# A change to a kernel

A Trainium2 kernel in raw Bass. Each change is traced through the code before it is run; then its result is given, and at the end why.

## The inputs

The reference program's inputs, by name, type and shape:

~~~text
L0_attn_x: float32 [2, 2048, 256]
L0_attn_Wq: float32 [256, 2048]
L0_attn_Wk: float32 [256, 2048]
L0_attn_Wv: float32 [256, 2048]
L0_attn_Wo: float32 [2048, 256]
L0_attn_betas: float32 [1, 16, 1, 128]
L0_ffn_gate_w: float32 [32, 256]
L0_ffn_gate_bias: float32 [32]
L0_ffn_w1: float32 [32, 256, 128]
L0_ffn_w2: float32 [32, 128, 256]
L0_ffn_w3: float32 [32, 256, 128]
L0_ffn_shared_gate: float32 [256, 256]
L0_ffn_shared_up: float32 [256, 256]
L0_ffn_shared_down: float32 [256, 256]
~~~

## The kernel

This version passes the check below. Parts that the changes do not touch are left out, as marked.

~~~python
import math
import concourse.bass as bass
from concourse import mybir
from contextlib import ExitStack
fp32 = mybir.dt.float32
fp32r = mybir.dt.float32r
u32 = mybir.dt.uint32
i32 = mybir.dt.int32
ALU = mybir.AluOpType
ACT = mybir.ActivationFunctionType
AX = mybir.AxisListType
B, S, D = 2, 2048, 256
H, DK = 16, 128
SEG = 64
BLK = 2 * SEG
NBLK = S // BLK
NC = D // 128
HG = 4
NG = H // HG
# ... lines 20 to 27 left out
CAP = 2 * (256 * TOPK // E)
# ... lines 29 to 44 left out
    def link(ins, alone=False):
# ... lines 46 to 51 left out
def layer(nc, ctx, io, scratch, out):
# ... lines 53 to 69 left out
    NT = NBLK * NG
# ... lines 71 to 88 left out
    with ExitStack() as first:
        w_hi, w_lo = (first.enter_context(nc.sbuf_tensor(name, [128, NG, 3, NC, HG * DK], fp32r))
                      for name in ("w_hi", "w_lo"))
    shared_place = sb("shared_place", [128, 2 * NG * 3 * NC * HG * DK])
    with ExitStack() as first:
        xt_hi, xt_lo = (first.enter_context(nc.sbuf_tensor(name, [128, NC, 2, BLK], fp32r))
                        for name in ("xt_hi", "xt_lo"))
        step_place = first.enter_context(nc.sbuf_tensor("step_place", [128, STEP_PLACE], fp32))
    expert_place = sb("expert_place", [128, STEP_PLACE + 2 * NC * 2 * BLK])
    w_land = shared_place[:, NG * 3 * NC * HG * DK:].rearrange(
        "p (g m c n) -> p g m c n", g=NG, m=3, c=NC)
# ... lines 100 to 115 left out
    first_picks = shared_place[:, NG * 3 * NC * HG * DK:NG * 3 * NC * HG * DK + PART]
    first_kept = shared_place[:, NG * 3 * NC * HG * DK + PART:NG * 3 * NC * HG * DK + PART + CAP]
# ... lines 118 to 207 left out
    names = ("w_hi_done w_lo_done bt_arrived bt_exp bt_ready bt_stored "
# ... lines 209 to 211 left out
             "q_mm k_mm v_mm s_mm kt_mm pt_mm numk_mm numq_mm upd_mm av_mm att_mm "
             "q_raw q_parts q_sig k_raw k_parts k_sig v_ready vb_ready vo_ready ksig_ready "
# ... lines 214 to 231 left out
    ROUNDS = CAP // 8
# ... lines 233 to 242 left out
    GATE_STEPS, PICK_STEP, STATS_STEPS, NEWTONS = 20, 15, 5, 3
    LN_STEPS = STATS_STEPS + 3 * NEWTONS
    def blocks(eng, body):
        for blk in range(NBLK):
# ... lines 247 to 249 left out
    def _(sp):
# ... lines 251 to 257 left out
        def load_betas(n):
            if n:
                sp.wait_ge(s["vb_ready"], 2 * n)
            g = n % NG
# ... lines 262 to 282 left out
        def load_picks():
            sp.wait_ge(s["pickv_stored"], 16 * B * (NBLK - 2))
            sp.wait_ge(s["v_mm"], 2 * (NT - NG + 1))
# ... lines 286 to 290 left out
        def body(blk, first, last):
            n = blk * NG
            if last:
                load_picks()
            load_betas(n + 1)
            if first:
                load_x(1)
                for g in range(2, NG):
# ... lines 299 to 315 left out
            if not first:
                store_columns(blk)
            if last:
                shared_loads()
            load_betas(n + 3)
            if not first:
                load_res(blk)
            if last:
                more_columns()
            if not last:
# ... lines 326 to 328 left out
            if not first:
                store_routing(blk)
                if not last:
# ... lines 332 to 389 left out
        def shared_loads():
            sp.wait_ge(s["v_mm"], 2 * (NT - NG + 2))
# ... lines 392 to 396 left out
        def more_columns():
            sp.wait_ge(s["v_mm"], 2 * (NT - NG + 3))
# ... lines 399 to 428 left out
            for b in range(B):
                sp.dma_start(yt[:, k * YB:(k + 1) * YB, b, :], y[:, k * YB:(k + 1) * YB, b, :]
                             ).then_inc(acc_arrived[k], 16)
        def store(lo, hi):
            for b in range(B):
                sp.dma_start(o[:, lo:hi, b, :], acc[:, lo:hi, b, :]).then_inc(s2["out_stored"], 16)
        for k in range(NK - 1):
            sp.wait_ge(s2["y_added"], k + 1)
            store(k * YB, (k + 1) * YB)
        sp.wait_ge(s2["y_added"], NK)
        store((NK - 1) * YB, NBLK - TG)
        for k in range(NBLK - TG, NBLK):
            sp.wait_ge(s2["acc_ready"], k + 1)
            store(k, k + 1)
        sp.wait_ge(s2["out_stored"], 16 * B * (NK + TG))
    @block.gpsimd
    def _(pool):
        nc.gpsimd.memset(ident[:, :], 0.0).then_inc(s["ident_ready"], 1)
        for i in range(2):
            nc.gpsimd.memset(by_piece[i][:, :], 0.0).then_inc(s["ident_ready"], 1)
        pool.wait_ge(s["ident_ready"], 3)
        nc.gpsimd.affine_select(out=ident[:, :], in_=ident[:, :], compare_op=ALU.not_equal,
                                fill=1.0, base=0, pattern=[[-1, 128]], channel_multiplier=1
                                ).then_inc(s["ident_ready"], 1)
        for i in range(2):
            nc.gpsimd.affine_select(out=by_piece[i][:, :], in_=by_piece[i][:, :],
                                    compare_op=ALU.not_equal, fill=1.0, base=-SEG * i,
                                    pattern=[[-SEG + 2 * SEG * i, 2], [-1, PIECES], [-PIECES, QR]],
                                    channel_multiplier=1).then_inc(s["ident_ready"], 1)
        nc.gpsimd.memset(mask[:, :], 0.0).then_inc(s["const_ready"], 1)
        pool.wait_ge(s["const_ready"], 1)
        for half in range(2):
            rows = ROWS[half]
            nc.gpsimd.affine_select(out=mask[rows, :], in_=mask[rows, :], compare_op=ALU.is_ge,
                                    fill=MASKED, base=0, pattern=[[-1, SEG]],
                                    channel_multiplier=1).then_inc(s["const_ready"], 1)
        pool.wait_ge(s["const_ready"], 3)
        for b in range(B):
            nc.gpsimd.iota(desc[b * E:(b + 1) * E, :], pattern=[[-1, BLK]], base=N - b * S,
                           channel_multiplier=0, allow_small_or_imprecise_dtypes=True
                           ).then_inc(s["desc_ready"], 1)
        def values_kept(n, seg):
            pool.wait_ge(s["v_ready"], 2 * n + seg + 1)
            pool.wait_ge(s["rows_arrived"], 16 * (n + 1))
            if n:
                pool.wait_ge(s["upd_mm"], 2 * (n - 1) + seg + 1)
            nc.gpsimd.tensor_tensor(dl[seg][:, :, 0:DK], val[:, seg, :, :], beta_rows[:, :, :],
# ... lines 476 to 482 stand in the diff
        pool.wait_ge(s["desc_ready"], B)
        nc.gpsimd.iota(junk[:, :], pattern=[[0, NB], [128, 2]], base=N, channel_multiplier=1,
                       allow_small_or_imprecise_dtypes=True).then_inc(s2["id_ready"], 1)
        nc.gpsimd.memset(first_half[:, :], 0.0).then_inc(s2["id_ready"], 1)
        pool.wait_ge(s2["id_ready"], 2)
        nc.gpsimd.memset(first_half[HALF[0], :], 1.0).then_inc(s2["id_ready"], 1)
        nc.gpsimd.iota(spare[:, :], pattern=[[1, CAP]], base=0, channel_multiplier=0,
                       allow_small_or_imprecise_dtypes=True).then_inc(s2["id_ready"], 1)
        pool.wait_ge(s2["id_ready"], 4)
        pool.wait_ge(s["zero_ready"], 2)
        for seg in range(2):
            values_kept(0, seg)
        for seg in range(2):
            values_attended(0, seg)
        def body(blk, first, last):
            for g in range(NG):
                n = blk * NG + g
                nxt = not (last and g == NG - 1)
                pool.wait_ge(s["s_max"], n + 1)
                nc.gpsimd.tensor_tensor(sm[:, :, :], sm[:, :, :],
                                        smx[:, :].unsqueeze(2).to_broadcast([128, T, SEG]),
                                        ALU.subtract).then_inc(s["s_shifted"], 1)
                pool.wait_ge(s["s_inv"], 2 * n + 2)
                nc.gpsimd.tensor_tensor(sm[:, :, :], sm[:, :, :],
                                        sinv[:, :].unsqueeze(2).to_broadcast([128, T, SEG]),
                                        ALU.mult).then_inc(s["p_ready"], 1)
                if nxt:
                    for seg in range(2):
                        values_kept(n + 1, seg)
                    for seg in range(2):
                        values_attended(n + 1, seg)
        blocks(pool, body)
        pool.wait_ge(s["gate_step"], GATE_STEPS * NBLK)
        last_rows = scratch["rows"][0:N, :].rearrange("(b n p) d -> n p b d", b=B, p=BLK)
        pool.dma_start(last_rows[NBLK - 1:NBLK].rearrange("n p b d -> p (n b) d"), xrow[:, :, :]
                       ).then_inc(s2["last_row_stored"], 16)
        pool.wait_ge(s["row_stored"], 16 * NBLK)
        pool.wait_ge(s2["last_row_stored"], 16)
        pool.wait_ge(s["zeroed"], 16 * (NBLK + 1))
        pool.wait_ge(s2["top_step"], 4 * ROUNDS + 3)
        pool.dma_start(scratch["toks"], idxf[:, 2, :]).then_inc(s2["toks_stored"], 16)
        def gather(p):
            if p >= RB:
                pool.wait_ge(s2["t_mm"], p - RB + 1)
                pool.wait_ge(s2["wc_ready"], (p - RB) // 2 + 1)
            pool.indirect_dma_start(
                out=rows_in[:, p % RB, :], out_offset=None, in_=scratch["rows"],
# ... lines 530 to 558 left out
    def _(act):
        act.dma_start(betas, io["betas"].rearrange("a h b d -> (a h b) d")
                      ).then_inc(s["bt_arrived"], 16)
        def split_hi(g, i):
            m = FIRST[i]
            act.wait_ge(w_arrived[m], 16 * (g + 1))
            nc.scalar.activation(w_hi[:, g, m, :, :].rearrange("p c n -> p (c n)"),
                                 w_land[:, g, m, :, :].rearrange("p c n -> p (c n)"), ACT.Copy
                                 ).then_inc(s["w_hi_done"], 1)
# ... lines 568 to 592 left out
        def values(n, seg):
            act.wait_ge(s["v_mm"], 2 * n + seg + 1)
            if n:
                act.wait_ge(s["vo_ready"], 2 * (n - 1) + seg + 1)
            nc.scalar.activation(val[:, seg, :, :].rearrange("p j d -> p (j d)"),
                                 seg_bank[seg][:, :], ACT.Copy).then_inc(s["v_ready"], 1)
# ... lines 599 to 604 left out
        def read_out(n, seg):
            act.wait_ge(s["rdq_ready"], 2 * n + seg + 1)
            act.wait_ge(s["rdk_ready"], 4 * n + 2 * seg + (2 if 2 * n + seg + 1 < 2 * NT else 1))
            to = am[0][:, n % 2] if seg == 0 else am[1][:, 0]
            for j in range(HG):
                if j == H3 and 2 * n + seg + 1 < 2 * NT:
                    act.wait_ge(s["dl_ready"], 2 * n + seg + 1)
                t, at = chain(1, j)
                r = HG + (j + 1) % HG
                ins = nc.scalar.activation(to[:, j, :], t[:, at:at + DK], ACT.Copy,
                                           scale=rd[:, seg, r:r + 1])
            ins.then_inc(s["am_ready"], 1)
        def attended(n, g, blk):
            if blk is not None:
                act.wait_ge(s["wo_used"], PIECES // WC * blk)
            for seg in range(2):
                act.wait_ge(s["att_mm"], 2 * n + seg + 1)
                rows = att[:, :, :].rearrange("p a (s g m) -> p a s g m", s=2, m=HG * QR)
                nc.scalar.activation(
                    rows[:, :, seg, g, :], seg_bank[seg][:, :].rearrange("p (a m) -> p a m", m=HG * QR),
                    ACT.Copy).then_inc(s["att_ready"], 1)
        xt_hi_part(1)
        for i in range(3):
            split_hi(0, i)
        act.wait_ge(s["bt_arrived"], 16)
        nc.scalar.activation(bt[0], betas, ACT.Exp, scale=-1.0).then_inc(s["bt_exp"], 1)
        for h in range(2):
            keys(0, h)
        act.wait_ge(s["gwt_mm"], 1)
        nc.scalar.activation(gwt[:, :, :], bank_s[:, 0:NC * E], ACT.Copy
                             ).then_inc(s["gwt_ready"], 1)
        for seg in range(2):
            values(0, seg)
        for h in range(2):
            queries(0, h)
        for i in range(3):
            split_hi(1, i)
        for h in range(2):
            key_rows(0, h)
        def body(blk, first, last):
            for g in range(NG):
                n = blk * NG + g
                nxt = not (last and g == NG - 1)
                read_out(n, 0)
                if nxt:
                    for h in range(2):
                        keys(n + 1, h)
                act.wait_ge(s["s_shifted"], n + 1)
                nc.scalar.activation(sm[:, :, :], sm[:, :, :], ACT.Exp, scale=KSCALE
                                     ).then_inc(s["s_exp"], 1)
                if not nxt:
                    shared_silu(0, 0)
                if n:
                    attended(n - 1, (g - 1) % NG, None if first or g == 0 else blk)
                if nxt:
                    for h in range(2):
                        queries(n + 1, h)
                if g == 1 and not first:
                    side_x1t(blk)
                if g == 2 and not last:
                    x_turn(blk + 2)
                read_out(n, 1)
                if nxt:
                    values(n + 1, 0)
                act.wait_ge(s["pt_mm"], n + 1)
                nc.scalar.activation(pt[:, :, :, :].rearrange("p j s q -> p (j s q)"),
                                     bank_s[:, :], ACT.Copy).then_inc(s["pt_ready"], 1)
                if nxt:
                    values(n + 1, 1)
                if first and g + 2 < NG:
                    for i in range(3):
                        split_hi(g + 2, i)
                if g == 1 and not first:
                    logits_exp(blk)
                if g == 2 and not last:
                    act.wait_ge(s["v_mm"], 2 * (n + 2))
                    xt_hi_part(blk + 2)
                if nxt:
                    for h in range(2):
                        key_rows(n + 1, h)
        def logits_exp(blk):
            act.wait_ge(s["lg_mm"], blk)
            nc.scalar.activation(eg[:, :, :], bank_a[:, 0:B * E], ACT.Exp, scale=-1.0
                                 ).then_inc(s["lg_exp"], 1)
        def side_x1t(blk):
            act.wait_ge(s["x1t_mm"], blk)
            nc.scalar.activation(turned[:, :], bank_v[:, :], ACT.Copy).then_inc(s["x1t_ready"], 1)
        def shared_silu(g, fc):
            act.wait_ge(s2["g_mm"], FC * g + fc + 1)
            if g:
                act.wait_ge(s2["sh_ready"], FC * (g - 1) + fc + 1)
            nc.scalar.activation(sil[:, fc, :], bank_g[fc][:, :], ACT.Silu
                                 ).then_inc(s2["sil_ready"], 1)
        blocks(act, body)
        attended(NT - 1, NG - 1, None)
        for part in (0, 2):
            ins = nc.scalar.activation(merge[:, :, part, CAP:128],
                                       ident[:, CAP:128].unsqueeze(1).to_broadcast([128, MB, CAP]),
                                       ACT.Copy)
        ins.then_inc(s2["ident_kept"], 1)
        shared_silu(0, 1)
        side_x1t(NBLK)
        logits_exp(NBLK)
        for g in range(1, FRONT):
            for fc in range(FC):
                shared_silu(g, fc)
        def columns(p):
            act.wait_ge(s2["t_mm"], p + 1)
            if p >= 2:
                act.wait_ge(s2["h_mm"], p - 1)
            nc.scalar.activation(rt[:, p % 2, :, :], bank_t[:, 0:NC * 128], ACT.Copy
                                 ).then_inc(s2["rt_ready"], 1)
        def silu(p):
            act.wait_ge(s2["h_mm"], p + 1)
            if p:
                act.wait_ge(s2["hh_ready"], p)
            nc.scalar.activation(hs[:, :], bank_h[p % 2][:, 0:F], ACT.Silu
                                 ).then_inc(s2["silu_ready"], 1)
        def hidden_columns(p):
            act.wait_ge(s2["ht_mm"], p + 1)
            if p:
                act.wait_ge(s2["y_mm"], p)
# ... lines 727 to 747 left out
    def _(dve):
        def split_lo(g, i):
            m = FIRST[i]
            dve.wait_ge(s["w_hi_done"], 3 * g + i + 1)
            nc.vector.tensor_tensor(w_lo[:, g, m, :, :].rearrange("p c n -> p (c n)"),
                                    w_land[:, g, m, :, :].rearrange("p c n -> p (c n)"),
                                    w_hi[:, g, m, :, :].rearrange("p c n -> p (c n)")
                                    .bitcast(fp32), ALU.subtract).then_inc(s["w_lo_done"], 1)
# ... lines 756 to 793 left out
            nc.vector.tensor_tensor(xt_lo[:, :, :, :].rearrange("p c s t -> p (c s t)"),
                                    bank_v[:, :] if count == 1 else x_cols,
                                    xt_hi[:, :, :, :].rearrange("p c s t -> p (c s t)")
                                    .bitcast(fp32), ALU.subtract).then_inc(s["xt_lo_ready"], 1)
        def sigma_q(n, h):
            dve.wait_ge(s["q_parts"], 2 * (2 * n + h + 1))
            t = sigq[:, n % 2, HB * h:HB * h + HB, :, :, :].rearrange("p j s b t -> p (j s b t)")
            nc.vector.scalar_tensor_tensor(out=t, in0=t, scalar=1.0, in1=bank_p[h][:, :],
                                           op0=ALU.min, op1=ALU.add).then_inc(s["q_sig"], 1)
        def sigma_k(n, h):
            dve.wait_ge(s["k_parts"], 2 * (2 * n + h + 1))
            t = sigk[:, n % 2, HB * h:HB * h + HB, :, :, :].rearrange("p j s b t -> p (j s b t)")
            nc.vector.scalar_tensor_tensor(out=t, in0=t, scalar=1.0, in1=bank_p[h][:, :],
                                           op0=ALU.min, op1=ALU.add).then_inc(s["k_sig"], 1)
        def delta(n, seg, more=True):
            dve.wait_ge(s["numk_mm"], 2 * n + seg + 1)
            if more:
                nc.vector.reciprocal(rd[:, seg, 0:H3], chain_k[:, DK:DK + (H3 - 1) * ZC + 1:ZC]
                                     ).then_inc(s["rdk_ready"], 1)
            nc.vector.reciprocal(rd[:, seg, H3:H3 + 2], chain_3[:, DK:DK + ZC + 1:ZC]
                                 ).then_inc(s["rdk_ready"], 1)
            dve.wait_ge(s["numq_mm"], 2 * n + seg + 1)
            nc.vector.reciprocal(rd[:, seg, H3 + 2:2 * HG], chain_q[:, DK:DK + (H3 - 1) * ZC + 1:ZC]
                                 ).then_inc(s["rdq_ready"], 1)
            if not more:
                return
            dve.wait_ge(s["rdk_ready"], 4 * n + 2 * seg + 2)
            dve.wait_ge(s["vb_ready"], 2 * n + seg + 1)
            dve.wait_ge(s["vo_ready"], 2 * n + seg + 1)
            for j in range(HG):
                t, at = chain(0, j)
                ins = nc.vector.scalar_tensor_tensor(
                    out=dl[seg][:, j, 0:DK], in0=t[:, at:at + DK], scalar=rd[:, seg, j:j + 1],
                    in1=dl[seg][:, j, 0:DK], op0=ALU.mult, op1=ALU.subtract)
            ins.then_inc(s["dl_ready"], 1)
        def state_last(n, g, seg):
            dve.wait_ge(s["upd_mm"], 2 * n + seg + 1)
            for b in range(B):
                m = mem[:, HG * g + H3, b, :]
                ins = nc.vector.tensor_tensor(m, m, change(b, H3), ALU.subtract)
            ins.then_inc(s["mem3_ready"], 1)
        def state(n, g, seg):
            dve.wait_ge(s["upd_mm"], 2 * n + seg + 1)
            for b in range(B):
                m = mem[:, HG * g:HG * g + H3, b, :]
                ins = nc.vector.tensor_tensor(
                    m, m, (chain_k, chain_q)[b][:, 0:H3 * ZC].rearrange("p (j z) -> p j z", j=H3),
# ... lines 841 to 848 stand in the diff
                                        ).then_inc(s["att_summed"], 1)
        def residual(blk):
            dve.wait_ge(s["wo_used"], PIECES // WC * blk)
            dve.wait_ge(s["x1_stored"], 16 * blk)
            dve.wait_ge(s["xres_arrived"], 16 * blk)
            nc.vector.tensor_tensor(x1.rearrange("p b d -> p (b d)"), bank_v[:, :], turned[:, :],
                                    ALU.add).then_inc(s["x1_ready"], 1)
        def x1_stats(blk):
            dve.wait_ge(s["x1_ready"], blk)
            norm_stats(ln_x1, x1, "ln2_step", (blk - 1) * LN_STEPS)
        def x1_newton(blk, first_round, rounds):
            norm_newton(ln_x1, rounds, "ln2_step",
                        (blk - 1) * LN_STEPS + STATS_STEPS + 3 * first_round)
        def x1_apply(blk):
            dve.wait_ge(s["row_stored"], 16 * blk)
            norm_apply(ln_x1, xrow, x1, "x1_normed")
        def gate_link(blk, before):
            return link_on(dve, s["gate_step"], (blk - 1) * GATE_STEPS + before, s["dve_noted"])
        def gate_scores(blk):
            dve.wait_ge(s["lg_exp"], blk)
            link, v = gate_link(blk, 0), nc.vector
            link(v.tensor_scalar_add(eg[:, :, :], eg[:, :, :], 1.0))
            link(v.reciprocal(score[:, :, :], eg[:, :, :]))
            link(v.tensor_tensor(scb[:, :, :], score[:, :, :], gbias[:, :, :], ALU.add), True)
        def gate_group_sums(blk):
            link, v = gate_link(blk, 3), nc.vector
            for b in range(B):
                for i in range(GR):
                    ins = v.max(g8[:, b, i, :], scb[:, b, GE * i:GE * i + GE])
            link(ins)
            link(v.tensor_tensor(gsx[:, :, 0:GR], g8[:, :, :, 0], g8[:, :, :, 1], ALU.add), True)
        def gate_groups(blk):
            link, v = gate_link(blk, 5), nc.vector
            for b in range(B):
                ins = v.max(gtop[:, b, :], gsx[:, b, :])
            link(ins)
            link(v.tensor_copy(glist[:, :, 0:2], gtop[:, :, 0:2]), True)
            for b in range(B):
                ins = v.match_replace(out=grp[:, b, :], in_to_replace=glist[:, b, :],
                                      in_values=gsx[:, b, :], imm_value=BIG)
            link(ins)
            link(v.tensor_scalar(gm[:, :, :], grp[:, :, 0:GR], BIG, None, ALU.is_equal))
        def gate_best(blk):
            link, v = gate_link(blk, 9), nc.vector
            link(v.tensor_tensor(tmpa[:, :, :].rearrange("p b (g e) -> p b g e", g=GR),
# ... lines 894 to 899 stand in the diff
            link(v.tensor_copy(tlist[:, :, 0:TOPK], ttop[:, :, 0:TOPK]), True)
        def gate_picks(blk):
            link, v = gate_link(blk, 13), nc.vector
            for b in range(B):
                ins = v.match_replace(out=trp[:, b, :], in_to_replace=tlist[:, b, :],
                                      in_values=tmpx[:, b, :], imm_value=BIG)
            link(ins)
            link(v.tensor_scalar(pick[:, :, :], trp[:, :, 0:E], BIG, None, ALU.is_equal))
        def gate_weights(blk):
            link, v = gate_link(blk, PICK_STEP), nc.vector
            link(v.tensor_tensor(wsel[:, :, :], score[:, :, :], pick[:, :, :], ALU.mult))
            link(v.tensor_reduce(wsum[:, 0, :], wsel[:, :, :], axis=AX.X, op=ALU.add))
            link(v.tensor_scalar_add(wsum[:, 1, :], wsum[:, 0, :], 1e-20))
            link(v.reciprocal(wsum[:, 2, :], wsum[:, 1, :]))
            for b in range(B):
                ins = v.tensor_scalar(xrow[:, b, D:ROW], wsel[:, b, :], wsum[:, 2, b:b + 1], 2.0,
                                      ALU.mult, ALU.mult)
            link(ins)
        def picks(blk):
            dve.wait_ge(s["pickt_mm"], blk)
            dve.wait_ge(s["desc_ready"], B + blk - 1)
            if blk >= NBLK - 1:
                to = mid[:, 4 * CAP:] if blk < NBLK else last_picks[:, CAP:]
                for b in range(B):
                    e = slice(b * E, (b + 1) * E)
                    ins = nc.vector.tensor_tensor(to[:, b * BLK:(b + 1) * BLK], bank_a[e, 0:BLK],
                                                  desc[e, :], ALU.mult)
                ins.then_inc(s["pickv_ready"], 1)
            else:
                dve.wait_ge(s["pickv_stored"], 16 * B * (blk - 1))
                nc.vector.tensor_tensor(pickv, bank_a[0:B * E, 0:BLK],
                                        desc[:, :], ALU.mult).then_inc(s["pickv_ready"], 1)
            if blk < NBLK:
                dve.wait_ge(s["pickv_ready"], blk + 1)
                nc.vector.tensor_scalar_add(desc[:, :], desc[:, :], -float(BLK)
                                            ).then_inc(s["desc_ready"], 1)
        def first_earliest(k):
            dve.wait_ge(s["list_step"], k) if k else dve.wait_ge(s["picks_arrived"], 16 * 4)
            kept = first_kept[:, k // 2 * 8:k // 2 * 8 + 8]
            ins = (nc.vector.max(kept, first_picks) if k % 2 == 0 else
                   nc.vector.match_replace(out=first_picks, in_to_replace=kept,
                                           in_values=first_picks, imm_value=-1.0))
            ins.then_inc(s["list_step"], 1)
        done_rounds = [0]
        def earliest(count):
            for _ in range(count):
                first_earliest(done_rounds[0])
                done_rounds[0] += 1
# ... lines 948 to 951 left out
        x_newton(1, 0, NEWTONS)
        x_apply()
        xt_lo_part(1)
        for i in range(3):
            split_lo(0, i)
        dve.wait_ge(s["bt_exp"], 1)
        link = link_on(dve, s["bt_ready"], 0)
# ... lines 959 to 961 left out
        nc.vector.memset(mem[:, :, :, DK:ZC], 1.0 / DK)
        for seg in range(2):
            nc.vector.memset(dl[seg][:, :, DK:ZC], -1.0)
        nc.vector.memset(gsx[:, :, :], SENT)
        nc.vector.memset(glist[:, :, :], SENT)
        nc.vector.memset(tmpx[:, :, :], SENT)
        nc.vector.memset(tlist[:, :, :], SENT).then_inc(s["zero_ready"], 1)
        dve.wait_ge(s["zero_ready"], 2)
        for h in range(2):
            sigma_k(0, h)
        for h in range(2):
            sigma_q(0, h)
        for i in range(3):
            split_lo(1, i)
        def shared_mul(g, fc):
            dve.wait_ge(s2["sil_ready"], FC * g + fc + 1)
            dve.wait_ge(s2["u_mm"], FC * g + fc + 1)
            if g:
                dve.wait_ge(s2["d_mm"], TG * g)
            nc.vector.tensor_tensor(sh[:, fc, :], sil[:, fc, :], bank_u[fc][:, :], ALU.mult
                                    ).then_inc(s2["sh_ready"], 1)
        def shared_add(g, k):
            dve.wait_ge(s2["d_mm"], TG * g + k + 1)
            a = acc[:, TG * g + k, :, :].rearrange("p b d -> p (b d)")
            nc.vector.tensor_tensor(a, a, bank_d[k][:, :], ALU.add).then_inc(s2["acc_ready"], 1)
        link = link_on(dve, s2["top_step"], 0)
        def top8(out, values, r):
            link(nc.vector.max(out[:, 8 * r:8 * r + 8], values))
            link(nc.vector.match_replace(out=values, in_to_replace=out[:, 8 * r:8 * r + 8],
                                         in_values=values, imm_value=-1.0))
        dve.wait_ge(s["const_ready"], 3)
        dve.wait_ge(s["bt_stored"], 32)
        def body(blk, first, last):
            for g in range(NG):
                n = blk * NG + g
                nxt = not (last and g == NG - 1)
                if n:
                    attended(n - 1)
                delta(n, 0)
                dve.wait_ge(s["s_mm"], n + 1)
                if n:
                    dve.wait_ge(s["pt_mm"], n)
                nc.vector.tensor_tensor(
                    sm[:, :, :], bank_s[:, :].rearrange("p (t c) -> p t c", t=T),
                    mask[:, :].unsqueeze(1).to_broadcast([128, T, SEG]), ALU.add
                    ).then_inc(s["s_masked"], 1)
# ... lines 1008 to 1015 stand in the diff
                state(n, g, 0)
                dve.wait_ge(s["s_exp"], n + 1)
                nc.vector.tensor_reduce(ssum[:, :], sm[:, :, :], axis=AX.X, op=ALU.add
# ... lines 1019 to 1056 stand in the diff
                    state_last(n, g, 1)
# ... lines 1058 to 1064 stand in the diff
                                        first_kept[q * E:(q + 1) * E, :])
        ins.then_inc(s["lists_kept"], 1)
        shared_mul(0, 0)
        dve.wait_ge(s["pickv_ready"], NBLK)
        dve.wait_ge(s["lists_kept"], 1)
        for r in range(ROUNDS):
            top8(last_picks, mid, r)
        residual(NBLK)
        x1_stats(NBLK)
        x1_newton(NBLK, 0, NEWTONS)
        x1_apply(NBLK)
        shared_mul(0, 1)
        gate_scores(NBLK)
# ... lines 1078 to 1083 stand in the diff
        shared_mul(1, 0)
        dve.wait_ge(s["pickv_ready"], NBLK + 1)
        for k in range(NK - 1):
            dve.wait_ge(acc_arrived[k], 16)
        for r in range(ROUNDS):
            top8(sel, last_picks, r)
            if r < 2:
                shared_add(0, r)
            if r == 2:
                shared_mul(1, 1)
            if r == 6:
                shared_mul(2, 0)
        dve.wait_ge(s2["id_ready"], 4)
        link(nc.vector.scalar_tensor_tensor(out=idxf[:, 0, :], in0=sel[:, :], scalar=0.0,
                                            in1=spare[:, :], op0=ALU.is_equal, op1=ALU.mult))
        link(nc.vector.scalar_tensor_tensor(out=idxf[:, 1, :], in0=sel[:, :], scalar=-1.0,
                                            in1=idxf[:, 0, :], op0=ALU.mult, op1=ALU.add))
        link(nc.vector.tensor_scalar_add(idxf[:, 2, :], idxf[:, 1, :], float(N)))
        dve.wait_ge(s2["sel_mm"], 1)
        nc.vector.tensor_copy(idx[:, :], bank_t[:, 0:NP]).then_inc(s2["idx_ready"], 1)
        nc.vector.tensor_copy(tokf[:, :], bank_t[:, 0:NP]).then_inc(s2["idx_ready"], 1)
        shared_mul(2, 1)
        for k in range(TG):
            shared_add(1, k)
        shared_mul(3, 0)
        for k in range(TG):
            shared_add(2, k)
        shared_mul(3, 1)
        def weights(q):
            for k in range(2):
                dve.wait_ge(gathered[2 * q + k], 16)
            flat = rows_in[:, :, :].rearrange("p k d -> p (k d)")
            for h in range(2):
                at = 2 * q % RB * ROW + D + 4 * q + h
                ins = nc.vector.tensor_copy(wc[HALF[h], 2 * q:2 * q + 2],
                                            flat[HALF[h], at:at + ROW + 3:ROW + 2])
            ins.then_inc(s2["wc_ready"], 1)
        def hidden(p):
            dve.wait_ge(s2["silu_ready"], p + 1)
            if p:
                dve.wait_ge(s2["ht_mm"], p)
            nc.vector.tensor_tensor(hh[:, :], hs[:, :], bank_h[p % 2][:, F:2 * F], ALU.mult
                                    ).then_inc(s2["hh_ready"], 1)
        def scaled(p):
            dve.wait_ge(s2["y_mm"], p + 1)
            dve.wait_ge(s2["wc_ready"], p // 2 + 1)
            if p >= 4:
# ... lines 1131 to 1203 left out
    def _(pe):
# ... lines 1205 to 1237 left out
                        c = (j * B + b) * SEG
                        ins = mm(bank_s[ROWS[seg], c:c + SEG], qraw[:, j, seg, b, :],
                                 kraw[:, j, seg, b, :], start=True, stop=True)
            ins.then_inc(s["s_mm"], 1)
        def key_transposes(n, h):
            pe.wait_ge(s["q_sig"], 2 * n + h + 1)
            for j in range(HB):
                for seg in range(2):
                    c = (j * 2 + seg) * DK
                    ins = nc.tensor.transpose(
                        bank_p[h][:, c:c + DK],
                        sigk[:, n % 2, HB * h + j, seg, :, :].rearrange("p b t -> p (b t)"),
                        ident[:, :])
            ins.then_inc(s["kt_mm"], 1)
        def numerators(n, g, seg):
            if n or seg:
                pe.wait_ge(s["mem_ready"], 2 * n + seg)
            if seg == 0:
                pe.wait_ge(s["k_sig"], 2 * n + 2)
                pe.wait_ge(s["q_sig"], 2 * n + 2)
            def head(kind, j):
                sig = (sigk, sigq)[kind][:, n % 2]
                t, at = chain(kind, j)
                for b in range(B):
                    half = b if seg == 0 or kind == 0 else 1 - b
                    ins = mm(t[ROWS[half], at:at + ZC], sig[:, j, seg, b, :],
                             mem[:, HG * g + j, b, :], start=True, stop=True)
                return ins
            for j in range(HG):
                head(0, j)
            head(1, H3).then_inc(s["numk_mm"], 1)
            for j in range(H3):
                ins = head(1, j)
            ins.then_inc(s["numq_mm"], 1)
        def update(n, seg):
            pe.wait_ge(s["dl_ready"], 2 * n + seg + 1)
            pe.wait_ge(s["am_ready"], 2 * n + seg + 1)
            if seg == 0:
                pe.wait_ge(s["s_masked"], n + 1)
            else:
                pe.wait_ge(s["pt_ready"], n + 1)
            for j in range(HG):
                for b in range(B):
                    ins = mm(change(b, j), ksig[ROWS[b], j, seg, :], dl[seg][ROWS[b], j, :],
                             start=True, stop=True)
            ins.then_inc(s["upd_mm"], 1)
        def attend(n, more):
# ... lines 1285 to 1301 stand in the diff
                out = seg_bank[seg][:, :].rearrange("p (b a j q) -> p b a j q", b=B, j=HG, q=QR)
                t = am[0][:, n % 2] if seg == 0 else am[1][:, 0]
                for j in range(HG):
                    ins = nc.tensor.transpose(out[:, :, :, j, :], t[:, j, :], by_piece[seg][:, :])
                ins.then_inc(s["att_mm"], 1)
        def probability_transposes(n):
            pe.wait_ge(s["p_ready"], n + 1)
            for j in range(HG):
                ins = nc.tensor.transpose(
                    bank_s[:, j * BLK:(j + 1) * BLK],
                    sm[:, j * B:j * B + B, :].rearrange("p b t -> p (b t)"), ident[:, :])
            ins.then_inc(s["pt_mm"], 1)
        def project_out(blk, n):
            pe.wait_ge(s["att_ready"], 2 * n)
            for i in range(PIECES):
                if i % WC == 0:
                    pe.wait_ge(wo_arrived[i % WR // WC], 16 * ((PIECES * (blk - 1) + i) // WR + 1))
                for b in range(B):
                    ins = mm(bank_v[:, b * D:(b + 1) * D], att[:, b * PIECES + i, :],
                             wo[:, i % WR, :], start=(i == 0 and b == 0), stop=(i == PIECES - 1),
                             skip_group_check=True)
                if i % WC == WC - 1:
                    ins.then_inc(s["wo_used"], 1)
        def x1_transposes(blk):
            pe.wait_ge(s["x1_normed"], blk)
            for c in range(NC):
                for b in range(B):
                    ins = nc.tensor.transpose(bank_v[:, (c * B + b) * BLK:(c * B + b + 1) * BLK],
                                              xrow[:, b, c * 128:(c + 1) * 128], ident[:, :])
            ins.then_inc(s["x1t_mm"], 1)
        def logits(blk):
            pe.wait_ge(s["x1t_ready"], blk)
            for b in range(B):
                for c in range(NC):
                    ins = mm(bank_a[:, b * E:(b + 1) * E], x1t[:, c, b, :], gwt[:, c, :],
                             start=c == 0, stop=c == NC - 1)
            ins.then_inc(s["lg_mm"], 1)
        def pick_transposes(blk):
            pe.wait_ge(s["gate_step"], GATE_STEPS * (blk - 1) + PICK_STEP)
            nc.tensor.transpose(bank_a[0:B * E, 0:BLK], pick[:, :, :].rearrange("p b e -> p (b e)"),
                                ident[:, :]).then_inc(s["pickt_mm"], 1)
        pe.wait_ge(s["ident_ready"], 6)
        pe.wait_ge(s["x_normed"], 1)
        x_transposes()
        pe.wait_ge(s["gw_arrived"], 16)
        for c in range(NC):
            ins = nc.tensor.transpose(bank_s[:, c * E:(c + 1) * E], gw[:, c * 128:(c + 1) * 128],
# ... lines 1349 to 1355 left out
        for seg in range(2):
# ... lines 1357 to 1391 left out
        def pair_tokens():
            pe.wait_ge(s2["top_step"], 4 * ROUNDS + 3)
# ... lines 1394 to 1444 left out
        def body(blk, first, last):
            for g in range(NG):
                n = blk * NG + g
                gn = (g + 1) % NG
                nxt = not (last and g == NG - 1)
                numerators(n, g, 0)
                if nxt:
                    if g == NG - 1:
                        pe.wait_ge(s["xt_lo_ready"], blk + 2)
                    if first and g + 1 < NG:
# ... lines 1455 to 1475 left out
                if g == 0 and not first:
                    project_out(blk, n)
                if g == 1 and not first:
                    x1_transposes(blk)
                if g == 2 and not last:
# ... lines 1481 to 1485 left out
                if nxt:
                    if g == 0 and not first:
                        pe.wait_ge(s["x1_ready"], blk)
                    if g == 1 and not first:
                        pe.wait_ge(s["x1t_ready"], blk)
                    if g == 2 and not last:
# ... lines 1492 to 1495 left out
                if nxt and not first and g % 2:
                    pe.wait_ge(s["v_ready"], 2 * (n + 1) + 1)
                if g == 1 and not first:
                    logits(blk)
                if g == 3 and not first:
# ... lines 1501 to 1503 left out
                if g == 1 and not first:
                    pe.wait_ge(s["lg_exp"], blk)
                if g == 3 and not first:
# ... lines 1507 to 1589 left out
~~~

## The check

Each version is built for the chip and then run in the instruction-level simulator with its race detector on. The run must end, and the outputs must be finite and agree with the reference within bounds. A version can fail by a data race, a semaphore race, a deadlock, NaN or inf, wrong values, a read of memory that it has not written, or a refusal by the build. The simulator fills memory that was never written with NaN and refuses most reads of bytes that still belong to an earlier tile.

## Change 1, to the kernel above

~~~diff
--- before.py
+++ after.py
@@ -476,7 +476,7 @@
                                     ALU.mult).then_inc(s["vb_ready"], 1)
         def values_attended(n, seg):
             if n:
-                pool.wait_ge(s["av_mm"], 2 * (n - 1) + seg + 1)
+                pool.wait_ge(s["av_mm"], n)
             pool.wait_ge(s["vb_ready"], 2 * n + seg + 1)
             nc.gpsimd.tensor_tensor(vo[:, seg, :, :], val[:, seg, :, :], dl[seg][:, :, 0:DK],
                                     ALU.subtract).then_inc(s["vo_ready"], 1)
@@ -841,8 +841,8 @@
                     ALU.subtract)
             ins.then_inc(s["mem_ready"], 1)
         def attended(n):
+            dve.wait_ge(s["av_mm"], n + 1)
             for seg in range(2):
-                dve.wait_ge(s["av_mm"], 2 * n + seg + 1)
                 dve.wait_ge(s["am_ready"], 2 * n + seg + 1)
                 t = (am[0][:, n % 2] if seg == 0 else am[1][:, 0]).rearrange("p j d -> p (j d)")
                 nc.vector.tensor_tensor(t, t, seg_bank[seg][:, :], ALU.add
@@ -894,6 +894,8 @@
                                  scb[:, :, :].rearrange("p b (g e) -> p b g e", g=GR),
                                  gm[:, :, :].unsqueeze(3).to_broadcast([128, B, GR, GE]), ALU.mult))
             link(v.tensor_scalar_add(tmpx[:, :, 0:E], tmpa[:, :, :], 0.0), True)
+        def gate_top(blk):
+            link, v = gate_link(blk, 11), nc.vector
             for b in range(B):
                 ins = v.max(ttop[:, b, :], tmpx[:, b, 0:E])
             link(ins)
@@ -1008,8 +1010,22 @@
                 dve.wait_ge(s["s_masked"], n + 1)
                 nc.vector.tensor_reduce(smx[:, :], sm[:, :, :], axis=AX.X, op=ALU.max
                                         ).then_inc(s["s_max"], 1)
+                if g == 1 and not first:
+                    x1_newton(blk, 1, 1)
+                if g == 3 and not first:
+                    gate_best(blk)
                 if nxt:
                     sigma_k(n + 1, 0)
+                if first and g + 2 < NG:
+                    split_lo(g + 2, 0)
+                if g == 1 and not first:
+                    x1_newton(blk, 2, 1)
+                if g == 2 and not first:
+                    gate_scores(blk)
+                if g == 3 and not first:
+                    gate_top(blk)
+                if last:
+                    earliest((1, 1, 0, 0)[g])
                 state_last(n, g, 0)
                 if nxt:
                     sigma_k(n + 1, 1)
@@ -1019,38 +1035,38 @@
                                         ).then_inc(s["s_inv"], 1)
                 dve.wait_ge(s["s_inv"], 2 * n + 1)
                 nc.vector.reciprocal(sinv[:, :], ssum[:, :]).then_inc(s["s_inv"], 1)
+                if first and g + 2 < NG:
+                    split_lo(g + 2, 1)
                 if g == 0 and not last:
                     x_stats(blk + 2)
+                if g == 1 and not first:
+                    x1_apply(blk)
                 if g == 2 and not first:
-                    gate_scores(blk)
+                    gate_group_sums(blk)
                 if g == 3 and not first:
                     gate_picks(blk)
                 if last:
-                    earliest((0, 1, 2, 2)[g])
+                    earliest((1, 0, 0, 0)[g])
                 delta(n, 1, nxt)
                 if nxt:
                     for h in range(2):
                         sigma_q(n + 1, h)
                 if first and g + 2 < NG:
-                    for i in range(3):
-                        split_lo(g + 2, i)
+                    split_lo(g + 2, 2)
                 if g == 0 and not first:
                     residual(blk)
                     x1_stats(blk)
-                    x1_newton(blk, 0, NEWTONS)
-                    x1_apply(blk)
+                    x1_newton(blk, 0, 1)
                 if g == 1 and not last:
                     x_newton(blk + 2, 0, NEWTONS)
                     x_apply()
                 if g == 2 and not first:
-                    gate_group_sums(blk)
                     gate_groups(blk)
-                    gate_best(blk)
                 if g == 3 and not first:
                     gate_weights(blk)
                     picks(blk)
                 if last:
-                    earliest((1, 3, 3, 3)[g])
+                    earliest((0, 2, 1, 0)[g])
                 if g == 2 and not last:
                     xt_lo_part(blk + 2)
                 if nxt:
@@ -1058,7 +1074,7 @@
                     state(n, g, 1)
         blocks(dve, body)
         attended(NT - 1)
-        earliest(1)
+        earliest(2 * ROUNDS - 7)
         dve.wait_ge(s["list_step"], 2 * ROUNDS)
         for q in range(4):
             ins = nc.vector.tensor_copy(mid[:, q * CAP:(q + 1) * CAP],
@@ -1078,6 +1094,7 @@
         gate_group_sums(NBLK)
         gate_groups(NBLK)
         gate_best(NBLK)
+        gate_top(NBLK)
         gate_picks(NBLK)
         gate_weights(NBLK)
         picks(NBLK)
@@ -1285,17 +1302,17 @@
             pe.wait_ge(s["pt_ready"], n + 1)
             if not more:
                 pe.wait_ge(s["att_ready"], 2 * n)
-            for seg in range(2):
-                pe.wait_ge(s["vo_ready"], 2 * n + seg + 1)
-                if more:
-                    pe.wait_ge(s["v_ready"], 2 * (n + 1) + seg + 1)
-                for j in range(HG):
+            pe.wait_ge(s["vo_ready"], 2 * n + 2)
+            if more:
+                pe.wait_ge(s["v_ready"], 2 * (n + 1) + 2)
+            for j in range(HG):
+                for seg in range(2):
                     for b in range(B):
                         half = b if seg == 0 else 1 - b
                         ins = mm(seg_bank[seg][ROWS[half], j * DK:(j + 1) * DK],
                                  pt[ROWS[b], j, seg, :], vo[ROWS[b], seg, j, :],
                                  start=True, stop=True)
-                ins.then_inc(s["av_mm"], 1)
+            ins.then_inc(s["av_mm"], 1)
         def attended_transposes(n):
             for seg in range(2):
                 pe.wait_ge(s["att_summed"], 2 * n + seg + 1)
~~~

### Trace

1. Hunks in order.
 - Pool `values_attended`: the `av_mm` wait goes from `2 * (n - 1) + seg + 1` to `n`; buffer `vo`.
 - DVE `attended`: one wait `av_mm >= n + 1` before the segment loop; buffers `am`, `seg_bank`.
 - `gate_best` is split; its `v.max` and `tlist` copy become `gate_top`, with link base 11; semaphore `gate_step`.
 - DVE body, middle: adds `x1_newton(blk, 1, 1)`, `gate_best`, `split_lo(g + 2, 0)`, `x1_newton(blk, 2, 1)`, `gate_scores`, `gate_top` and `earliest((1, 1, 0, 0)[g])`.
 - DVE body, later: `split_lo(g + 2, 1)` and `(…, 2)` are spread, `x1_apply` moves from g=0 to g=1, the gate pieces move earlier, and the `earliest` tuples become `(1, 0, 0, 0)` and `(0, 2, 1, 0)`.
 - After the blocks: `earliest(1)` becomes `earliest(2 * ROUNDS - 7)`; semaphore `list_step`.
 - Tail: `gate_top(NBLK)` after `gate_best(NBLK)`.
 - PE `attend`: waits for both segments first, loops heads outside segments, increments `av_mm` once.

2. `av_mm` counts. PE now ends `attend(n)` with a single `ins.then_inc(s["av_mm"], 1)`, so the value after index n is n+1. At n=0, DVE waits 1; Pool skips. At n=1, Pool waits `n` = 1, meaning attend(0) is complete before `vo` is overwritten. At n=63 (NT = 16·4 = 64), DVE `attended(63)` waits 64, which is the last increment. Could the single increment fire before the segment 0 matmuls are done? The Trainium skill's TensorE page states that matmuls start and complete in program order, so an increment on the last one covers all. The printed waits agree with the new count.

3. `attend` waits. `vo_ready >= 2 * n + 2` and `v_ready >= 2 * (n + 1) + 2` are the old seg=1 values, now met before either bank is written. Does demanding them early form a cycle? The second `v_ready` increment comes from ACT `values(n + 1, 1)`, which waits `v_mm >= 2(n+1)+2` and `vo_ready >= 2n+2`. Pool issues `values_attended(n, ·)` one index earlier, waiting `av_mm >= n`, the preceding attend. Neither waits on attend(n), and the old body already required the same values halfway. Interleaving `seg_bank[0]` and `seg_bank[1]` writes is safe for these readers: the reads of both by ACT's `values(n + 1, ·)` are covered by `v_ready`, and the reads by DVE's `attended(n)` come after the one increment. Each matmul is its own `start=True, stop=True` group, so no partial sum is lost by the new loop order. This place closes.

4. Gate steps. `gate_scores` starts at 0 with three links, `gate_group_sums` at 3 with two, `gate_groups` at 5 with four, `gate_best` at 9 with two, `gate_top` at 11 with two and `gate_picks` at 13. In the body the order is scores, sums, groups at g=2, then best, top, picks, weights at g=3. The bases follow one another and no step is lost. In the tail, `gate_best`, `gate_top`, `gate_picks` are in the same order. `ttop` and `tlist` are still written before `gate_picks` reads `tlist`.

5. Does `gate_scores` at its earlier place in g=2 find `lg_exp >= blk`? ACT issues `logits_exp(blk)` at the end of its g=1 trip, after PE's `logits(blk)` in g=1. DVE meets the wait in g=2 after `s_max`, so its producers are one index earlier. No cycle shows here.

6. The layer-norm steps. `STATS_STEPS` is 5. `x1_newton(blk, 0, 1)` begins at 5, `(blk, 1, 1)` at 8, `(blk, 2, 1)` at 11, together three rounds of three steps; `x1_apply` follows in g=1. PE's `x1_transposes` waits `x1_normed >= blk` in g=1. DVE must reach `x1_apply` in g=1, past `state_last(n, g, 0)` on `upd_mm` and the wait `s_exp >= n + 1`. ACT's exp precedes its `side_x1t` in g=1. Where PE issues `update(n, 0)` and the score work relative to `x1_transposes` is in omitted lines, so this closure is left open.

7. `split_lo` pieces. For g=0 and g=1 of the first block, `split_lo(g + 2, 0)`, `(…, 1)`, `(…, 2)` wait `w_hi_done >= 3(g+2)+i+1`. ACT issues `split_hi(g + 2, i)` only near the end of its own trip g, after `values(n + 1, 1)`. Does ACT need something from DVE that now sits behind `split_lo(g + 2, 0)`? At g=0, n=0: DVE stands at `split_lo(2, 0)` waiting `w_hi_done >= 7`. ACT produces 1 to 6 in its printed prologue (`split_hi(0, i)`, `split_hi(1, i)`), and 7 comes from the trip-0 loop `split_hi(2, 0)`. Before that loop ACT executes `read_out(0, 1)`, which waits `rdq_ready >= 2`.

8. Who gives `rdq_ready` its second increment? Only `delta(0, 1, nxt)` in the printed DVE code, with `.then_inc(s["rdq_ready"], 1)`, the first coming from `delta(0, 0)`. In the new DVE order, `delta(0, 1)` stands after `split_lo(2, 0)` and `split_lo(2, 1)`. DVE therefore waits on `w_hi_done` 7, ACT waits on `rdq_ready` 2 in `read_out(0, 1)`, and `split_hi(2, 0)` lies behind that. In the old order all three pieces came after `delta(n, 1, nxt)`. ACT also needs `pt_mm`, whose `p_ready` needs `s_inv`, written by DVE after `split_lo(2, 0)`. The printed calls close the cycle, unless an omitted ACT line issues `split_hi(2, ·)` earlier; the printed prologue and body are continuous, so no such call stands there.

9. `earliest` counts. `merge[:, :, part, CAP:128]` is filled from a broadcast of width CAP, so CAP = 64 and `ROUNDS = CAP // 8` = 8. Old last-block trips: 5 + 10 = 15, plus `earliest(1)` = 16 = `2 * ROUNDS`. New: (1,1,0,0) gives 2, (1,0,0,0) gives 1, (0,2,1,0) gives 3, total 6. Then `earliest(2 * ROUNDS - 7)` gives 9, total 15.

10. The next line is `dve.wait_ge(s["list_step"], 2 * ROUNDS)`, a wait for 16. Each printed step adds one in `first_earliest`, so the semaphore stops at 15. Could an omitted line add the missing step? The old total exactly matches 16 without one, and the DVE body and its tail up to this wait are fully given. DVE would stop here for ever, independently of step 8.

11. Weighing. The handshake and gate regroupings in steps 2 to 4 are consistent. Two waits cannot be met on any schedule: `split_lo(2, 0)` in the very first trip, which stands ahead of the `delta(0, 1)` that ACT needs before `split_hi(2, 0)`; and, even were that met, `list_step` reaching 15 of 16 after the blocks. The first is met earliest. Both leave engines waiting with no wrong data yet written out, so the expected failure is a deadlock.

Verdict before the run: it deadlocks (chance of passing: 2 in 100).

### Result

The version deadlocked.

~~~text
DeadlockException: Deadlock detected!
simulate(): machine quiescent with 55 timeline(s) still parked — deadlock:
  core 0 I-12357: parked on SemWait { wait: SyncWait { sync_type: semaphore, id: 137, ant_name: Some("k_sig"), wait_mode: sem_ge_imm, wait_value: Some(4), wait_reg: None }, receive_overhead_ns: 29 }
  core 0 I-2177: parked on SemWait { wait: SyncWait { sync_type: semaphore, id: 121, ant_name: Some("q_mm"), wait_mode: sem_ge_imm, wait_value: Some(4), wait_reg: None }, rece
~~~

## Trying a fix

Steps 7 and 8 found the cycle. `k_sig` >= 4 needs `sigma_k(1, 1)`, behind `split_lo(2, 0)`; `q_mm` >= 4 likely parks ACT in `queries(1, 1)`, before `split_hi(2, 0)`. The message is cut after two of 55. Steps 9 and 10 found the other fault, 15 of 16.

~~~diff
--- before.py
+++ after.py
@@ -1017,6 +1017,4 @@
                 if nxt:
                     sigma_k(n + 1, 0)
-                if first and g + 2 < NG:
-                    split_lo(g + 2, 0)
                 if g == 1 and not first:
                     x1_newton(blk, 2, 1)
@@ -1036,6 +1034,4 @@
                 dve.wait_ge(s["s_inv"], 2 * n + 1)
                 nc.vector.reciprocal(sinv[:, :], ssum[:, :]).then_inc(s["s_inv"], 1)
-                if first and g + 2 < NG:
-                    split_lo(g + 2, 1)
                 if g == 0 and not last:
                     x_stats(blk + 2)
@@ -1053,5 +1049,6 @@
                         sigma_q(n + 1, h)
                 if first and g + 2 < NG:
-                    split_lo(g + 2, 2)
+                    for i in range(3):
+                        split_lo(g + 2, i)
                 if g == 0 and not first:
                     residual(blk)
@@ -1075,5 +1072,5 @@
         blocks(dve, body)
         attended(NT - 1)
-        earliest(2 * ROUNDS - 7)
+        earliest(2 * ROUNDS - 6)
         dve.wait_ge(s["list_step"], 2 * ROUNDS)
         for q in range(4):
~~~

With all three `split_lo` pieces after `delta(n, 1, nxt)` and `sigma_q`, DVE supplies `k_sig` 4 and `rdq_ready` 2 before it waits for `w_hi_done` 7, as the passing kernel did. Six `earliest` steps in the blocks and ten after them make 16. What remains is the later `x1_apply` against `x1_transposes`, the earlier `picks_arrived` wait, and any left-out wait on `av_mm` with the old count. These look sound but rest partly on lines not printed. Chance of passing: 80 in 100.

The patched version passed the check.

The pass confirms that both waits are now met: `w_hi_done` 7 and `list_step` 16. The patch cures the two faults, which no run tested apart, and gives up the spreading of the three `split_lo` pieces; the rest of the change stays. That ACT stood in `queries(1, 1)` was guessed from left-out lines, as the try's "likely" says. The patched version was not run on a chip.

## Why change 1 failed

Each engine's stream stops at an unmet wait, so no increment behind that wait is made. A wait may be moved ahead of a call only if its own increment does not need that call. In the starting kernel every `split_lo(g + 2, i)` piece of the body followed both `sigma_k(n + 1, 1)` and `delta(n, 1, nxt)`, which protected these lines. The two printed waits suggest that the cycle closed through PE: DVE waits for `w_hi_done` 7, ACT likely for `q_mm` 4 before `split_hi(2, 0)`, and PE likely for `k_sig` 4, which DVE gives only behind its wait. A chip would hang likewise (not run).

For the second fault the rule is a sum: the increments of a semaphore must reach its final wait, as the starting kernel's tuples and tail call did.

The trace in hindsight. Steps 7 and 8 decided the case: right DVE wait, right late `split_hi`. Step 8 is off in one place: "ACT waits on `rdq_ready` 2 in `read_out(0, 1)`"; likely ACT is parked earlier, since `queries(1, 1)` precedes that call. The `rdq_ready` arm is real but was likely not reached. Step 1 is also off where it says that "the gate pieces move earlier": `gate_scores` and `gate_group_sums` do, but `gate_best`, with the part that becomes `gate_top`, moves later, from g=2 to g=3. Step 4 has the order right.

Steps 9 and 10 recount correctly. The first run stopped before that wait, so this second fault was not run alone; the patched version has 2+1+3+10 = 16.

Steps 5 and 6 leaned on left-out lines. The pass of the patched version, which keeps those moves, settles them for the simulator, along with the `av_mm` and gate regroupings of steps 2 to 4.

To carry over. When pieces of one engine's work are moved ahead of calls that feed another engine, check that the partner's matching increment is issued before the partner needs, directly or through another engine, anything now behind the moved wait. When a counted job is redistributed over trips, re-add the total against its final wait.
